# A change to a kernel

A Trainium2 kernel in raw Bass. Each change is traced through the code before it is run; then its result is given, and at the end why.

## The inputs

From the reference program:

~~~python
kernel_name = 'mk_seq_preln_d1_jaxref_r8_f338ad'
_drawn_inputs = setup_inputs
def setup_inputs(seed: int=0):
    np.random.seed(seed)
    _w = jnp.asarray
    def _L0_attn_setup():
        import jax, jax.numpy as jnp
        import numpy as np
        B, S, E, H, D = (4, 256, 128, 16, 64)
        def _large_negative_number(dtype):
            return jnp.asarray(-0.7 * jnp.finfo(dtype).max, dtype=dtype)
        key = jax.random.key(seed)
        k1, k2, k3 = jax.random.split(key, 3)
        x = jax.random.normal(k1, (B, S, E), dtype=jnp.float32)
        qkv_w = jax.random.normal(k2, (E, H, 3 * D), dtype=jnp.float32) * (1.0 / np.sqrt(E))
        qkv_b = jnp.zeros((H, 3 * D), dtype=jnp.float32)
        out_w = jax.random.normal(k3, (H, D, E), dtype=jnp.float32) * (1.0 / np.sqrt(H * D))
        out_b = jnp.zeros((E,), dtype=jnp.float32)
        return {'x': x, 'qkv_w': qkv_w, 'qkv_b': qkv_b, 'out_w': out_w, 'out_b': out_b}
    _L0_attn_in = _L0_attn_setup()
    def _L0_ffn_setup():
        import jax, jax.numpy as jnp
        import numpy as np
        TOP_K = 2
        def _ffn(x, gw, uw, dw):
            return jax.nn.silu(x @ gw.T) * (x @ uw.T) @ dw.T
        key = jax.random.key(seed)
        ks = jax.random.split(key, 8)
        w = lambda k, shape: jax.random.normal(k, shape, jnp.float32) * 0.02
        return dict(x=jax.random.normal(ks[0], (4, 256, 128), jnp.float32), gate_w=w(ks[1], (8, 128)), expert_gate=w(ks[2], (8, 352, 128)), expert_up=w(ks[3], (8, 352, 128)), expert_down=w(ks[4], (8, 128, 352)), shared_gate=w(ks[5], (352, 128)), shared_up=w(ks[6], (352, 128)), shared_down=w(ks[7], (128, 352)))
    _L0_ffn_in = _L0_ffn_setup()
    _d = {'L0_attn_x': _L0_attn_in['x'], 'L0_attn_qkv_w': _L0_attn_in['qkv_w'], 'L0_attn_qkv_b': _L0_attn_in['qkv_b'], 'L0_attn_out_w': _L0_attn_in['out_w'], 'L0_attn_out_b': _L0_attn_in['out_b'], 'L0_ffn_gate_w': _L0_ffn_in['gate_w'], 'L0_ffn_expert_gate': _L0_ffn_in['expert_gate'], 'L0_ffn_expert_up': _L0_ffn_in['expert_up'], 'L0_ffn_expert_down': _L0_ffn_in['expert_down'], 'L0_ffn_shared_gate': _L0_ffn_in['shared_gate'], 'L0_ffn_shared_up': _L0_ffn_in['shared_up'], 'L0_ffn_shared_down': _L0_ffn_in['shared_down']}
    _x0 = _d['L0_attn_x']
    _d['L0_attn_x'] = jax.random.normal(jax.random.fold_in(jax.random.key(seed), 1), (1, 2048, 128), dtype=_x0.dtype)
    del _x0
    return _d
def setup_inputs(seed=0):
    import zlib
    import numpy as np
    out = dict(_drawn_inputs(seed))
    spreads = {'L0_attn_qkv_b': (0.0, 0.1), 'L0_attn_out_b': (0.0, 0.1)}
    factors = {'L0_ffn_gate_w': 8.0,
     'L0_ffn_expert_gate': 8.0,
     'L0_ffn_expert_up': 8.0,
     'L0_ffn_expert_down': 8.0,
     'L0_ffn_shared_gate': 5.962,
     'L0_ffn_shared_up': 5.923,
     'L0_ffn_shared_down': 5.963}
    for name, (base, spread) in spreads.items():
        noise = np.random.default_rng([zlib.crc32(name.encode()), seed]).standard_normal(out[name].shape)
        drawn = base * np.exp(spread * noise) if base else spread * noise
        out[name] = jnp.asarray(drawn.astype(out[name].dtype))
    for name, factor in factors.items():
        out[name] = (out[name] * factor).astype(out[name].dtype)
    return out
~~~

## The kernel

This version passes the check below. Parts that the changes do not touch are left out, as marked.

~~~python
from contextlib import ExitStack
import concourse.bass as bass
from concourse import mybir
F32, F32R = mybir.dt.float32, mybir.dt.float32r
F16, BF16, U32 = mybir.dt.float16, mybir.dt.bfloat16, mybir.dt.uint32
ALU, ACT = mybir.AluOpType, mybir.ActivationFunctionType
AX_X = mybir.AxisListType.X
P = 128
T = 2048
BLK = 512
NB = T // BLK
NT = T // P
H, D = 16, 64
PAIRS = H // 2
# ... lines 15 to 17 left out
PRING, STRING, BGRING = 5, 2, 3
# ... lines 19 to 22 left out
F, FC = 352, 3
EXPERTS = 8
SHARED = EXPERTS
STEPS = NB * FC
HRING, SRING = 3, 2
FLAG = 2
TILES = T * 2 // P + EXPERTS - 1
EARLY = (T - EXPERTS * (P - 1) + P - 1) // P
EW = 2 * 2 * F + 2 * FC * P
XRING, YRING, AHEAD = 12, 12, 2
SKIP = 8192
ROW = P + 1
# ... lines 35 to 39 left out
CHUNKS = 8
V_SLOTS = ((8, 13), (5, 12))
ATT_SLOTS = ((6, 8), (10, 12), (16, 18))
# ... lines 43 to 50 stand in the diff
def ends_block(n):
    b, p = GROUPS[n]
    return p == 2 * b + 1
def max_width(t, c):
    return min(BLK, P * (t + 1) - BLK * c)
# ... lines 56 to 63 left out
    for task in tasks:
# ... lines 65 to 100 left out
        slots = trial
        slots[SHIFT_SLOT].insert(0, ("shift", h + 1))
    return slots
# ... lines 104 to 110 stand in the diff
TASKS = PROLOGUE + [t for slots in SLOTS for slot in slots for t in slot] + TAIL
NUMBER = {t: k for k, t in enumerate(TASKS)}
BG_TOTAL = len(TASKS)
assert len(NUMBER) == BG_TOTAL
def wait(eng, sem, value):
    if not isinstance(value, int) or value > 0:
        eng.wait_ge(sem, value)
def layer_kernel(nc, x_t, qkv_w, qk_bias_in, v_bias, out_w, out_bias, gate_w_t, ffn_w, out_rows):
    ctx = ExitStack()
    with ctx:
# ... lines 121 to 124 left out
        def sem(name):
            return ctx.enter_context(nc.semaphore(name))
# ... lines 127 to 129 left out
        res = sb("res", [P, T], F32)
        xn_hi = sb("xn_hi", [P, T], F32R)
        xn_lo = sb("xn_lo", [P, T], F32R)
        xn = sb("xn", [P, T], F32)
# ... lines 134 to 145 left out
        rstd = sb("rstd", [P, NT], F32)
        attn = sb("attn", [P, NT, ROW], F32)
# ... lines 148 to 159 left out
        ident = sb("ident", [P, P], F32)
# ... lines 161 to 172 left out
        top_w = sb("top_w", [P, NT, 2], F32)
# ... lines 174 to 181 left out
        stats = sb("stats", [P, NT, 6], F32)
        mean_var = sb("mean_var", [P, NT, 2], F32)
# ... lines 184 to 194 left out
        tile_row = sb("tile_row", [P, TILES], U32)
        tile_expert = sb("tile_expert", [P, TILES], U32)
        place_u = sb("place_u", [P, 2, NT], U32)
        masked = [junk[:, k, :] for k in range(BGRING)]
        sq = prob[:, 0:2, :].rearrange("p a b -> p (a b)")
        pflat = prob[:, :, :].rearrange("p a b -> p (a b)")
# ... lines 201 to 207 stand in the diff
        reach = wo_flat[:, 0:P].rearrange("p (e j) -> p e j", e=EXPERTS)
        hot_slot = wo_flat[:, P:2 * P].rearrange("p (r t e) -> p r t e", r=2, e=EXPERTS)
        terms = wo_flat[:, 2 * P:2 * P + 2 * DUMP * EXPERTS].rearrange("p (k i e) -> p k i e", k=2, e=EXPERTS)
# ... lines 211 to 232 left out
        gathered = [v_words[1][:, k * ROW:(k + 1) * ROW] for k in range(XRING)]
        t_x_hi = [xn_hi[:, k * P:(k + 1) * P] for k in range(2)]
        t_x_lo = [xn_hi[:, (2 + k) * P:(3 + k) * P] for k in range(2)]
        y_rows = big[:, 0:2 * T].bitcast(F32).rearrange("p (t r d) -> p t r d", r=2, d=P)
# ... lines 237 to 239 left out
        st = psum("st", [P, STRING, 2, BLK], F32)
        bg = psum("bg", [P, BGRING, BLK], F32)
        pv = psum("pv", [P, BLK], F32)
        pv4 = pv[:, 0:4 * (D + 1)].rearrange("p (j c) -> p j c", c=D + 1)
# ... lines 244 to 249 stand in the diff
        wo_landed, wo_hi_ready, wo_lo_ready = sem("wo_landed"), sem("wo_hi_ready"), sem("wo_lo_ready")
        w_hi_ready, w_lo_ready = sem("w_hi_ready"), sem("w_lo_ready")
# ... lines 252 to 262 left out
        bg_ready, bg_drained = sem("bg_ready"), sem("bg_drained")
        qk_hi_ready, k_hi_landed = sem("qk_hi_ready"), sem("k_hi_landed")
        q_hi_landed = [sem(f"q_hi_landed{b}") for b in range(NB)]
        k_lo_landed = [sem(f"k_lo_landed{b}") for b in range(NB)]
# ... lines 267 to 269 left out
        router, router_exp = sem("router"), sem("router_exp")
        shared_landed = sem("shared_landed")
# ... lines 272 to 278 stand in the diff
        x_scattered = [sem(f"x_scattered{g}") for g in range(2)]
        x_gathered = [sem(f"x_gathered{k}") for k in range(XRING)]
        y_stored = [sem(f"y_stored{k}") for k in range(YRING)]
        t_x_ready, t_x_hi_ready, t_x_lo_ready = sem("t_x_ready"), sem("t_x_hi_ready"), sem("t_x_lo_ready")
        t_gu_ready, t_silu_done, t_h_done, t_turned = sem("t_gu_ready"), sem("t_silu_done"), sem("t_h_done"), sem("t_turned")
# ... lines 284 to 289 stand in the diff
        out_stored = sem("out_stored")
        list_consts = sem("list_consts")
        N_CONST = 5
        def columns(n):
            b, p = GROUPS[n]
            return (256 if p == 2 * b + 1 else 0), BLK
        def blk(b):
            return slice(b * BLK, (b + 1) * BLK)
        def tile(t):
            return slice(t * P, (t + 1) * P)
        def drained(task):
            return NUMBER[task] + 1
# ... lines 302 to 311 left out
        def part_shape(ap, j):
            return ap if j < 2 else ap.rearrange("p (c d) -> p c d", c=FC)
# ... lines 314 to 323 stand in the diff
        @block.sync
        def _(sp):
            def pair_weights(i):
                s = i % 2
                sp.dma_start(w_raw[s][:], qkv_w[:, 2 * i:2 * i + 2, :]).then_inc(w_landed[s], 16)
                sp.dma_start(qk_bias[s][:], qk_bias_in[i, :, :]).then_inc(w_landed[s], 16)
            for b in range(NB):
                sp.dma_start(res[:, blk(b)], x_t[:, blk(b)]).then_inc(x_landed[b], 16)
            pair_weights(0)
            sp.dma_start(wo_all[:], out_w.rearrange("(i p) e -> p i e", p=P)).then_inc(wo_landed, 16)
            sp.dma_start(vb[:], v_bias).then_inc(wo_landed, 16)
            sp.dma_start(obias[:], out_bias).then_inc(small_landed, 16)
            sp.dma_start(gate_w[:], gate_w_t).then_inc(small_landed, 16)
            pair_weights(1)
            sp.dma_start(shared_w[:], ffn_w[SHARED, :, :]).then_inc(shared_landed, 16)
            def spread_head(h):
                s = h % 2
                def copy_q_hi(b):
                    sp.wait_ge(qk_hi_ready, h * NB + b + 1)
# ... lines 343 to 345 left out
                def copy_k_lo(b):
                    sp.wait_ge(q_hi_landed[b], (h + 1) * 32)
                    sp.wait_ge(bg_drained, drained(("qk", h, b)))
# ... lines 349 to 385 left out
            for h in range(H):
                i, s = divmod(h, 2)
                if s == 0 and 0 < i < PAIRS - 1:
                    sp.wait_ge(st_ready, h * NG + 1)
# ... lines 390 to 392 left out
            def expert_weights(e):
                sp.dma_start(experts[:, e, :].bitcast(F32), part_dram[e, :, :]).then_inc(e_landed[e], 16)
            sp.wait_ge(stage_stored, 32 * len(STAGED))
            sp.wait_ge(st_ready, (H - 1) * NG + 1)
            for e in range(3):
                expert_weights(e)
            sp.wait_ge(st_ready, H * NG)
            for e in range(3, EXPERTS):
                expert_weights(e)
            for i in range(TILES):
                if i == 0:
                    sp.wait_ge(table_ready, 1)
                    sp.wait_ge(x_scattered[0], 16 * NT)
                if i == EARLY:
                    sp.wait_ge(table_ready, 2)
                    sp.wait_ge(x_scattered[1], 16 * NT)
                if i >= XRING:
                    j = i - XRING
                    sp.wait_ge(y_stored[j % YRING], 16 * (j // YRING + 1))
                row = sp.value_load(tile_row[0:1, i:i + 1], min_val=0, max_val=CAP_ROWS - P)
                sp.dma_start(gathered[i % XRING], row_dram[bass.ds(row, P), :]).then_inc(x_gathered[i % XRING], 16)
            for k in range(YRING):
                sp.wait_ge(y_stored[k], 16 * len(range(k, TILES, YRING)))
            for c in range(CHUNKS):
# ... lines 417 to 422 stand in the diff
        @block.gpsimd
        def _(pool):
            nc.gpsimd.memset(ones_mean[:], 1.0 / P).then_inc(ones_ready, 1)
            nc.gpsimd.memset(ident[:], 0.0).then_inc(pool_self, 1)
            pool.wait_ge(pool_self, 1)
            nc.gpsimd.affine_select(out=ident[:], in_=ident[:], compare_op=ALU.not_equal, fill=1.0, base=0,
# ... lines 429 to 525 left out
        def _(act):
# ... lines 527 to 544 left out
            def second_copy(b):
                rows_done(act, b)
                t = slice(4 * b, 4 * b + 4)
                nc.scalar.copy(second[:, t, 0:P], attn[:, t, 0:P]).then_inc(second_ready, 1)
# ... lines 549 to 557 left out
            def split_pair_weights(i):
                act.wait_ge(w_landed[i % 2], (i // 2 + 1) * 32)
                nc.scalar.copy(w_hi[i % 2], w_raw[i % 2][:, :, 0:2 * D]).then_inc(w_hi_ready, 1)
            def split_out_weights(i):
                act.wait_ge(wo_landed, 32)
                nc.scalar.copy(wo_hi[i % 2], wo_all[:, i, :]).then_inc(wo_hi_ready, 1)
            def exps(h, n):
# ... lines 565 to 567 left out
                wait(act, p_used, G - PRING + 1)
# ... lines 569 to 574 left out
            nc.scalar.copy(ident_b[:], ident[:]).then_inc(consts, 1)
            act.wait_ge(masks_ready, 2)
            nc.scalar.copy(mask_cols_b[:], mask_cols[:]).then_inc(consts, 1)
# ... lines 578 to 582 left out
            for h in range(H):
                i, s = divmod(h, 2)
                for n in range(NG):
                    exps(h, n)
                    if n in STAGE_SLOTS and 0 <= 2 * (h - STAGE_FROM) < len(STAGED):
                        stage_high(2 * (h - STAGE_FROM) + STAGE_SLOTS.index(n))
                    if n == SPLIT_SLOT and s == 0 and i + 1 < PAIRS:
# ... lines 590 to 599 stand in the diff
            silu_of(0)
            second_copy(0)
            silu_of(1)
# ... lines 603 to 625 stand in the diff
                nc.scalar.copy(t_h_hi[i % 2], bg[:, i % 2, 0:FC * P]).then_inc(t_h_hi_ready, 1)
            def tile_y_low(i):
# ... lines 628 to 634 stand in the diff
                if i < TILES:
                    act.wait_ge(t_gu_ready, i + 1)
                    nc.scalar.activation(t_silu[i % 2], st[:, i % 2, 0, 0:F], ACT.Silu).then_inc(t_silu_done, 1)
                if 1 <= i <= TILES:
                    tile_h_hi(i - 1)
                if i + AHEAD < TILES:
                    tile_x_hi(i + AHEAD)
# ... lines 642 to 647 stand in the diff
                dve.wait_ge(ln_spread, b + 1)
                nc.vector.tensor_tensor(xn[:, blk(b)], xn[:, blk(b)], mean_bank[b], ALU.mult).then_inc(xn_ready, 1)
                if b:
# ... lines 651 to 655 left out
            def first_norm():
# ... lines 657 to 666 left out
                normal(NB - 1)
                low_part(NB - 1)
            steps = [0]
            def own(ins):
# ... lines 671 to 677 stand in the diff
                own(nc.vector.tensor_scalar(variance, mean_var[:, t, 1], EPS, None, ALU.add))
                own(nc.vector.tensor_scalar(halved.bitcast(U32), variance.bitcast(U32), 1, None, ALU.logical_shift_right))
                own(nc.vector.tensor_copy(copy, halved.bitcast(U32)))
                own(nc.vector.tensor_scalar(newton[:, 0, 0:n].bitcast(U32), copy, -1.0, float(RSQRT_SEED),
                                            ALU.mult, ALU.add))
                own(nc.vector.tensor_scalar(var_half[:, 0:n], variance, -0.5, None, ALU.mult))
                y, square = newton[:, 0, 0:n], halved
                for k, constant in enumerate(RSQRT_STEPS):
                    other = y
                    if scratch is not None:
                        other = copy
                        own(nc.vector.tensor_copy(copy, y))
                    own(nc.vector.tensor_tensor(square, other, y, ALU.mult))
                    own(nc.vector.tensor_tensor(square, square, var_half[:, 0:n], ALU.mult))
                    out = newton[:, 1, 0:n] if k == 0 else rstd[:, t]
                    last = nc.vector.scalar_tensor_tensor(out=out, in0=square, scalar=constant, in1=y, op0=ALU.add,
# ... lines 694 to 699 stand in the diff
                for t in range(4 * b, 4 * b + 4):
                    last = nc.vector.tensor_scalar(out[:, t, 0:P], source[:, tile(t % 4)], mean_var[:, t, 0:1],
                                                   rstd[:, t:t + 1], ALU.subtract, ALU.mult)
                return last
            def router_top(g, bank):
                t = tiles_of(g)
                logits = bank[:, 0:8 * EXPERTS].rearrange("p (t e) -> p t e", e=EXPERTS)
# ... lines 707 to 726 left out
                nc.vector.tensor_tensor(lg[:, t, 0:EXPERTS], logits, top[:, t, 0:1].broadcast_to([P, 8, EXPERTS]),
                                        ALU.subtract).then_inc(bg_drained, 1)
# ... lines 729 to 777 left out
            def early_tiles():
                tiles_counted(0, ALU.is_ge, 1)
                own(nc.vector.tensor_scalar(step, n_tiles, -float(P), float(T), ALU.mult, ALU.add))
                running_ends()
# ... lines 782 to 796 left out
            def background_task(task):
                k = NUMBER[task]
                bank = bg[:, k % BGRING]
# ... lines 800 to 811 left out
                elif task[0] == "v":
# ... lines 813 to 816 left out
                    nc.vector.tensor_tensor(v_quad(i % 2, q, D + 1, VW), quad, v_quad(i % 2, q, 0, D), ALU.subtract
                                            ).then_inc(bg_drained, 1)
                elif task[0] == "max":
                    h, t, c = task[1:]
                    width = max_width(t, c)
                    if c == t // 4:
                        nc.vector.tensor_tensor_reduce(
                            masked[k % BGRING][:, 0:width], bank[:, 0:width], mask_wide[:, BLK - width:BLK], 1.0,
                            -3.0e38, ALU.add, ALU.max, row_max[:, t, c:c + 1]).then_inc(bg_drained, 1)
                    else:
                        nc.vector.tensor_reduce(row_max[:, t, c:c + 1], bank, AX_X, ALU.max).then_inc(bg_drained, 1)
                    if (t, c) == (NT - 1, NB - 1):
                        dve.wait_ge(bg_drained, k + 1)
                        nc.vector.tensor_reduce(neg_max[:], row_max[:], AX_X, ALU.max, negate=True
                                                ).then_inc(neg_max_ready, 1)
                elif task[0] == "shift":
                    wait(dve, shift_landed, task[1] * 16)
                    nc.vector.tensor_copy(shift_row[:], bank[0:NT, 0:P]).then_inc(bg_drained, 1)
                elif task[0] == "att_t":
                    i, b = task[1:]
                    if i == PAIRS - 1:
                        nc.vector.tensor_copy(att_whole, bank).then_inc(bg_drained, 1)
                        return
                    nc.vector.tensor_copy(att_hi, bank).then_inc(att_hi_ready, 1)
                    dve.wait_ge(att_hi_ready, i * NB + b + 1)
                    nc.vector.tensor_tensor(att_lo, bank, att_hi, ALU.subtract).then_inc(bg_drained, 1)
# ... lines 843 to 873 stand in the diff
                elif task[0] == "logits":
                    router_top(task[1], bank)
                elif task[0] == "ranks":
                    places(task[1], bank)
            def normalise(h, n):
# ... lines 879 to 883 left out
                nc.vector.tensor_tensor(attn[:, 4 * b:4 * b + 4, s * D:(s + 1) * D], pv4[:, :, 0:D],
                                        rden[:, B % 2].broadcast_to([P, 4, D]), ALU.mult).then_inc(attn_ready, 1)
# ... lines 886 to 890 left out
            nc.vector.tensor_tensor(res_bias[:], pv[:, 256:257], obias[:], ALU.add).then_inc(res_bias_ready, 1)
# ... lines 892 to 896 left out
            for h in range(H):
                for n in range(NG):
# ... lines 899 to 903 left out
                    if h == 1 and n == 0:
                        dve.wait_ge(list_consts, 5)
                        nc.vector.tensor_copy(attn[:, :, P:P + 1].bitcast(U32), ids[:, 0]).then_inc(ids_ready, 1)
                    if h == H - 1 and n == 3:
                        nc.vector.tensor_copy(second[:, :, P:P + 1].bitcast(U32), ids[:, 1]).then_inc(ids_ready, 1)
            normalise(H - 1, NG - 1)
            def hidden(q):
                dve.wait_ge(silu_done, q + 1)
                wait(dve, down_done, q - HRING + 1)
                nc.vector.tensor_tensor(h32[q % HRING], silu[q % SRING], st[:, q % 2, 1, :], ALU.mult
                                        ).then_inc(h_ready, 1)
# ... lines 915 to 932 stand in the diff
            background_task(("ranks", 1))
            hidden(7)
# ... lines 935 to 948 stand in the diff
                nc.vector.tensor_tensor(t_h_lo[i % 2], bg[:, i % 2, 0:FC * P], t_h_hi[i % 2], ALU.subtract
                                        ).then_inc(t_h_lo_ready, 1)
            def tile_y(i):
                dve.wait_ge(t_y_low_ready, i + 1)
                wait(dve, y_stored[i % YRING], 16 * (i // YRING))
# ... lines 954 to 959 stand in the diff
                    nc.vector.tensor_tensor(t_h32[i % 2], t_silu[i % 2], st[:, i % 2, 1, 0:F], ALU.mult
                                            ).then_inc(t_h_done, 1)
                if 1 <= i <= TILES:
                    tile_h_lo(i - 1)
                if i + AHEAD < TILES:
                    tile_x_lo(i + AHEAD)
                if i >= 2:
                    tile_y(i - 2)
                if i == 2:
                    table(EARLY, TILES - EARLY)
# ... lines 970 to 986 stand in the diff
                nc.tensor.matmul(out, w_hi_ap, x_hi_ap, start=start, stop=False, skip_group_check=skip)
                nc.tensor.matmul(out, w_hi_ap, x_lo_ap, start=False, stop=False, skip_group_check=skip)
                return nc.tensor.matmul(out, w_lo_ap, x_hi_ap, start=False, stop=stop, skip_group_check=skip)
            def first_norm():
                for b in range(NB):
# ... lines 992 to 994 left out
                for b in range(NB):
                    pe.wait_ge(ln_sq, b + 1)
                    for t in range(4):
                        mm = nc.tensor.matmul(y_bank[b][:, t:t + 1], sq[:, tile(4 * b + t)], ones_mean[:, 0:1],
                                              start=True, stop=True)
                    mm.then_inc(ln_var, 1)
                for b in range(NB):
                    pe.wait_ge(ln_rstd, b + 1)
                    for t in range(4 * b, 4 * b + 4):
                        mm = nc.tensor.matmul(mean_bank[b][:, tile(t % 4)], rstd[:, t:t + 1].broadcast_to([P, P]),
                                              ident[:], start=True, stop=True)
                    mm.then_inc(ln_spread, 1)
            def background_task(task):
                k = NUMBER[task]
                bank = bg[:, k % BGRING]
                wait(pe, bg_drained, k - BGRING + 1)
                if task[0] == "qk":
# ... lines 1012 to 1015 left out
                    mm3(bank, w_hi[ws][:, s], w_lo[ws][:, s], xn_hi[:, blk(b)], xn_lo[:, blk(b)], True, True
                        ).then_inc(bg_ready, 1)
                elif task[0] == "v":
                    i, q = task[1:]
                    pe.wait_ge(w_landed[i % 2], (i // 2 + 1) * 32)
                    for r in range(4):
                        mm = nc.tensor.matmul(bank[:, tile(r)], xn[:, tile(4 * q + r)], w_raw[i % 2][:, :, 2 * D:3 * D],
                                              start=True, stop=True)
                    mm.then_inc(bg_ready, 1)
                elif task[0] == "max":
# ... lines 1026 to 1031 left out
                    mm = nc.tensor.matmul(bank[:, 0:width], q_hihi[s][:, tile(t)],
                                          k_lohi[s][:, c * BLK:c * BLK + width], start=True, stop=True)
                    mm.then_inc(bg_ready, 1)
                elif task[0] == "shift":
                    pe.wait_ge(neg_max_ready, task[1] + 1)
                    nc.tensor.transpose(bank[0:NT, 0:P], neg_max[:], ident[:]).then_inc(bg_ready, 1)
                elif task[0] == "att_t":
                    i, b = task[1:]
                    pe.wait_ge(attn_ready, (i * 2 + 1) * NB + b + 1)
                    for r in range(4):
                        mm = nc.tensor.transpose(bank[:, tile(r)], attn[:, 4 * b + r, 0:P], ident[:])
                    mm.then_inc(bg_ready, 1)
                elif task[0] == "att_y":
                    i, b = task[1:]
                    pe.wait_ge(bg_drained, drained(("att_t", i, b)))
                    if i == PAIRS - 1:
                        nc.tensor.matmul(bank, wo_all[:, i, :], att_whole, start=True, stop=True).then_inc(bg_ready, 1)
                        return
                    pe.wait_ge(wo_lo_ready, i + 1)
# ... lines 1051 to 1057 stand in the diff
                    for t in range(4):
                        mm = nc.tensor.transpose(bank[:, tile(t)], res[:, tile(4 * b + t)], ident[:])
                    mm.then_inc(bg_ready, 1)
                elif task[0] == "rows_t":
                    b = task[1]
                    rows_done(pe, b)
                    for t in range(4):
                        mm = nc.tensor.transpose(bank[:, tile(t)], attn[:, 4 * b + t, 0:P], ident[:])
                    mm.then_inc(bg_ready, 1)
                elif task[0] == "logits":
                    g = task[1]
                    pe.wait_ge(bg_drained, drained(("rows_t", 2 * g + 1)))
                    for t in range(8):
                        mm = nc.tensor.matmul(bank[:, t * EXPERTS:(t + 1) * EXPERTS], xn[:, tile(8 * g + t)], gate_w[:],
                                              start=True, stop=True)
                    mm.then_inc(bg_ready, 1)
                elif task[0] == "ranks":
# ... lines 1075 to 1078 left out
                    ranks = bank[:, 0:8 * EXPERTS].rearrange("p (t e) -> p t e", e=EXPERTS)
                    nc.tensor.matmul(ranks, tri[:], chosen[:, t], start=True, stop=False, skip_group_check=True)
                    if g:
                        nc.tensor.matmul(ranks, ones[:], chosen_sum[:, 0:1].broadcast_to([P, 8, EXPERTS]),
                                         start=False, stop=False, skip_group_check=True)
                    for k in range(7):
                        nc.tensor.matmul(ranks[:, k + 1:8], ones[:], chosen[:, 8 * g + k:8 * g + k + 1].broadcast_to(
# ... lines 1086 to 1097 stand in the diff
                lo, hi = columns(n)
                if k == 0:
                    wait(pe, exp_done, G - STRING + 1)
# ... lines 1101 to 1110 left out
                mm = nc.tensor.matmul(out, k_hi_one[s][0:D + 1, tile(kt)], q_lo_shift[s][0:D + 1, q],
                                      start=False, stop=not diagonal)
                if k == 1 and not diagonal:
                    mm.then_inc(st_ready, 1)
            def masks(n):
# ... lines 1116 to 1118 left out
                for k in range(2):
                    j = 2 * p + k - 4 * b
                    mm = nc.tensor.matmul(st[:, n % STRING, k, tile(j)], ident_b[:], mask_cols_b[:],
                                          start=False, stop=True)
                mm.then_inc(st_ready, 1)
            def p_times_v(h, n, k):
# ... lines 1125 to 1134 left out
                for j in range(max(0, kt - 4 * b), 4):
# ... lines 1136 to 1141 left out
                    mm = nc.tensor.matmul(out, p_lo[:, n % PRING, cols], v[:, 0:D + 1],
# ... lines 1143 to 1148 left out
            for i in range(PAIRS):
                mm = nc.tensor.matmul(pv[:, 256:257], wo_all[:, i, :], vb[:, i:i + 1],
# ... lines 1151 to 1178 left out
            def down(q):
                b, c = divmod(q, FC)
                pe.wait_ge(h_ready, q + 1)
                if c == 0:
                    wait(pe, shared_summed, b)
                    pe.wait_ge(attn_ready, H * NB)
                nc.tensor.matmul(pv[:, :], shared_w[:, (2 * FC + c) * P:(2 * FC + c + 1) * P], h32[q % HRING], start=(c == 0),
                                 stop=(c == FC - 1)).then_inc(down_done, 1)
            def gate_up_shared(q):
# ... lines 1188 to 1190 left out
                wait(pe, h_ready, q - 1)
                if c == 0:
                    pe.wait_ge(bg_drained, drained(("rows_t", b)))
# ... lines 1194 to 1200 left out
            background_task(("att_y", PAIRS - 1, 3))
            gate_up_shared(2)
            background_task(("turn", 3))
            down(0)
            gate_up_shared(3)
# ... lines 1206 to 1213 stand in the diff
            background_task(("logits", 1))
            down(5)
            gate_up_shared(6)
# ... lines 1217 to 1239 stand in the diff
                if i < 2:
                    pe.wait_ge(h_ready, STEPS)
                w_hi_e = gu_hi[:, bass.ds(e, 1), :].rearrange("p o c -> p (o c)")
                w_lo_e = gu_lo[:, bass.ds(e, 1), :].rearrange("p o c -> p (o c)")
                g, u = st[:, i % 2, 0, 0:F], st[:, i % 2, 1, 0:F]
# ... lines 1245 to 1249 left out
                nc.tensor.matmul(u, t_x_lo[i % 2], w_hi_e[:, F:2 * F], start=False, stop=True).then_inc(t_gu_ready, 1)
            def turn_hidden(i):
                pe.wait_ge(t_h_done, i + 1)
                wait(pe, t_h_lo_ready, i - 1)
                if i < 2:
                    pe.wait_ge(bg_drained, BG_TOTAL)
                for c in range(FC):
                    k = min(P, F - c * P)
                    mm = nc.tensor.transpose(bg[0:k, i % 2, tile(c)], t_h32[i % 2][:, c * P:c * P + k], ident[:])
                mm.then_inc(t_turned, 1)
            def tile_down(i, e):
                pe.wait_ge(t_h_lo_ready, i + 1)
                wait(pe, t_y_ready, i)
                both = down_parts[:, bass.ds(e, 1), :, :, :].rearrange("p o c k d -> p (o c k d)")
                for c in range(FC):
                    k = min(P, F - c * P)
                    nc.tensor.matmul(t_y_bank, t_h_hi[i % 2][0:k, tile(c)], both[0:k, 2 * c * P:2 * (c + 1) * P],
                                     start=(c == 0), stop=False, skip_group_check=True)
                for c in range(FC):
                    k = min(P, F - c * P)
                    mm = nc.tensor.matmul(t_y_bank[:, 0:P], t_h_lo[i % 2][0:k, tile(c)],
# ... lines 1271 to 1284 stand in the diff
                if 1 <= i <= TILES:
                    turn_hidden(i - 1)
                if i + AHEAD == EARLY:
                    pe.wait_ge(table_ready, 2)
                if i + AHEAD < TILES:
                    expert[i + AHEAD] = pe.value_load(tile_expert[0:1, i + AHEAD:i + AHEAD + 1], min_val=0,
                                                      max_val=EXPERTS - 1)
# ... lines 1292 to 1297 stand in the diff
    import numpy as np
    import concourse.bacc as bacc
    from concourse.bass_utils import run_bass_kernel_spmd
    def rows(*parts):
# ... lines 1302 to 1331 left out
~~~

## The check

Each version is built for the chip and then run in the instruction-level simulator with its race detector on. The run must end, and the outputs must be finite and agree with the reference within bounds. A version can fail by a data race, a semaphore race, a deadlock, NaN or inf, wrong values, a read of memory that it has not written, or a refusal by the build. The simulator fills memory that was never written with NaN and refuses most reads of bytes that still belong to an earlier tile.

## Change 1, to the kernel above

~~~diff
--- before.py
+++ after.py
@@ -43,8 +43,8 @@
 ATT_LAST = (4, 6)
 LAST_HEAD = {5: [("att_t", PAIRS - 1, 0)], 6: [("att_y", PAIRS - 1, 0)], 7: [("turn", 0)],
              9: [("att_t", PAIRS - 1, 1), ("rows_t", 0)], 10: [("att_y", PAIRS - 1, 1)], 11: [("turn", 1)],
-             13: [("rows_t", 1)], 15: [("att_t", PAIRS - 1, 2)], 16: [("logits", 0)], 17: [("att_y", PAIRS - 1, 2)],
-             18: [("ranks", 0)], 19: [("turn", 2)]}
+             13: [("rows_t", 1)], 15: [("att_t", PAIRS - 1, 2)], 16: [("logits", 0)], 18: [("ranks", 0), ("att_y", PAIRS - 1, 2)],
+             19: [("turn", 2)]}
 STAGE_SLOTS = (9, 15)
 MAX_FROM, MAX_TO, SHIFT_SLOT = 4, 18, 18
 SPLIT_SLOT = 5
@@ -104,7 +104,7 @@
 PROLOGUE = [("qk", 0, b) for b in range(NB)]
 PROLOGUE += [("v", 0, q) for q in range(4)] + max_tasks(0) + [("shift", 0)]
 TAIL = [("att_t", PAIRS - 1, 3), ("att_y", PAIRS - 1, 3), ("turn", 3), ("rows_t", 2), ("rows_t", 3), ("logits", 1),
-        ("ranks", 1), ("base", 0), ("base", 1), ("base", 2), ("base", 3)]
+        ("ranks", 1)]
 STAGED = [(e, j) for e in range(EXPERTS) for j in range(3)]
 STAGE_FROM = 1
 SLOTS = [background(h) for h in range(H)]
@@ -201,7 +201,7 @@
         v_words = [v[:].bitcast(F32) for v in v_flat]
         low_words = p_lo[:, :, :].rearrange("p a b -> p (a b)").bitcast(F32)
         high_words = p_hi[:, :, :].rearrange("p a b -> p (a b)").bitcast(F32)
-        att_whole, x_rows = xn[:, 3 * BLK:4 * BLK], xn[:, 2 * BLK:3 * BLK]
+        att_whole = xn[:, 3 * BLK:4 * BLK]
         second = v_words[0][:, 0:NT * ROW].rearrange("p (t c) -> p t c", c=ROW)
         wo_flat = wo_all[:, :, :].rearrange("p i e -> p (i e)")
         wr_flat = [w[:, :, :].rearrange("p s c -> p (s c)") for w in w_raw]
@@ -244,6 +244,12 @@
         mean_bank = [st[:, b // 2, b % 2, :] for b in range(NB)]
         y_bank = [bg[:, 0, :], bg[:, 1, :], bg[:, 2, :], pv[:, :]]
         t_y_bank = bg[:, 2, 0:2 * P]
+        t_x_bank = [bg[:, 0, 0:P], bg[:, 1, 0:P], pv[:, 0:P]]
+        odd_bank = [st[:, 1, 0, :], st[:, 1, 1, :], bg[:, 0, :], pv[:, :]]
+        def sum_bank(t):
+            c = t // 2
+            return odd_bank[c % 4][:, tile(c // 4)] if t % 2 else st[:, 0, c // 4, tile(c % 4)]
+        weight_diag = xn[:, :].rearrange("p (r t d) -> p r t d", r=2, d=P)
         x_landed = [sem(f"x_landed{b}") for b in range(NB)]
         small_landed = sem("small_landed")
         w_landed = [sem(f"w_landed{s}") for s in range(2)]
@@ -272,7 +278,7 @@
         stage_landed, stage_hi_ready, stage_lo_ready = sem("stage_landed"), sem("stage_hi_ready"), sem("stage_lo_ready")
         stage_stored, fill_ready, filled = sem("stage_stored"), sem("fill_ready"), sem("filled")
         e_landed = [sem(f"e_landed{e}") for e in range(EXPERTS)]
-        ln_stats, ln_rows, ids_ready = sem("ln_stats"), sem("ln_rows"), sem("ids_ready")
+        ln_stats, ids_ready = sem("ln_stats"), sem("ids_ready")
         second_ready, res_added = sem("second_ready"), sem("res_added")
         hot_ready, places_ready = sem("hot_ready"), sem("places_ready")
         table_ready, shared_summed = sem("table_ready"), sem("shared_summed")
@@ -284,6 +290,7 @@
         t_h_hi_ready, t_h_lo_ready, t_down_done, t_y_ready = sem("t_h_hi_ready"), sem("t_h_lo_ready"), sem("t_down_done"), sem("t_y_ready")
         t_y_low_ready = sem("t_y_low_ready")
         y_landed, y_added, out_ready = [sem(f"y_landed{c}") for c in range(CHUNKS)], sem("y_added"), sem("out_ready")
+        base_turned, diag_ready, y_summed, odd_ready = sem("base_turned"), sem("diag_ready"), sem("y_summed"), sem("odd_ready")
         gu_ready, silu_done, h_ready = sem("gu_ready"), sem("silu_done"), sem("h_ready")
         down_done = sem("down_done")
         lg_ready = sem("lg_ready")
@@ -314,10 +321,7 @@
         def tiles_of(g):
             return slice(8 * g, 8 * g + 8)
         def rows_done(eng, b):
-            if b == 2:
-                eng.wait_ge(ln_rows, 1)
-            else:
-                eng.wait_ge(bg_drained, drained(("turn", b)))
+            eng.wait_ge(bg_drained, drained(("turn", b)))
         def chunk(c):
             return slice(c * NT // CHUNKS, (c + 1) * NT // CHUNKS)
         block = ctx.enter_context(nc.Block())
@@ -417,6 +421,7 @@
                 sp.dma_start(y_rows[:, chunk(c)], y_back[:, chunk(c)]).then_inc(y_landed[c], 16)
             for c in range(CHUNKS):
                 sp.wait_ge(out_ready, c + 1)
+                sp.wait_ge(odd_ready, c + 1)
                 sp.dma_start(out_view[:, chunk(c), :], res[:, :].rearrange("p (t d) -> p t d", d=P)[:, chunk(c), :]
                              ).then_inc(out_stored, 16)
             sp.wait_ge(out_stored, 16 * CHUNKS)
@@ -590,10 +595,6 @@
                         split_pair_weights(i + 1)
                     if n == SPLIT_SLOT and s == 1 and i + 1 < PAIRS - 1:
                         split_out_weights(i + 1)
-            def base_copy(b):
-                act.wait_ge(bg_drained, NUMBER["base", b])
-                act.wait_ge(bg_ready, drained(("base", b)))
-                nc.scalar.copy(res[:, blk(b)], bg[:, NUMBER["base", b] % BGRING, :]).then_inc(bg_drained, 1)
             def silu_of(q):
                 act.wait_ge(gu_ready, q + 1)
                 nc.scalar.activation(silu[q % SRING], st[:, q % 2, 0, :], ACT.Silu).then_inc(silu_done, 1)
@@ -603,23 +604,18 @@
             second_copy(1)
             silu_of(2)
             silu_of(3)
+            second_copy(2)
             silu_of(4)
             turned_xn_copy(2)
+            silu_of(5)
             turned_xn_copy(3)
-            silu_of(5)
-            second_copy(2)
             second_copy(3)
-            for q in range(6, 10):
+            for q in range(6, STEPS):
                 silu_of(q)
-            base_copy(0)
-            silu_of(10)
-            base_copy(1)
-            silu_of(11)
-            base_copy(2)
             def tile_x_hi(i):
                 act.wait_ge(t_x_ready, i + 1)
                 wait(act, t_gu_ready, i - 1)
-                nc.scalar.copy(t_x_hi[i % 2], pv[:, 0:P]).then_inc(t_x_hi_ready, 1)
+                nc.scalar.copy(t_x_hi[i % 2], t_x_bank[min(i, 2)]).then_inc(t_x_hi_ready, 1)
             def tile_h_hi(i):
                 act.wait_ge(t_turned, i + 1)
                 wait(act, t_down_done, i - 1)
@@ -628,7 +624,6 @@
                 act.wait_ge(t_down_done, i + 1)
                 wait(act, t_y_ready, i - 1)
                 nc.scalar.copy(t_y_low[i % 2], t_y_bank[:, P:2 * P]).then_inc(t_y_low_ready, 1)
-            base_copy(3)
             tile_x_hi(0)
             tile_x_hi(1)
             for i in range(TILES + 2):
@@ -642,6 +637,12 @@
                 if i >= 2:
                     tile_y_low(i - 2)
             router_exps()
+            rows = res[:, :].rearrange("p (t d) -> p t d", d=P)
+            act.wait_ge(base_turned, 1)
+            for c in range(CHUNKS):
+                t = 2 * c + 1
+                act.wait_ge(y_summed, c + 1)
+                nc.scalar.copy(rows[:, t], sum_bank(t)).then_inc(odd_ready, 1)
         @block.vector
         def _(dve):
             def normal(b):
@@ -671,7 +672,15 @@
                 steps[0] += 1
                 ins.then_inc(router, 1)
                 dve.wait_ge(router, steps[0])
-            def inverse_deviation(t0, n, scratch):
+            def statistics(b, bank):
+                for t in range(4):
+                    last = nc.vector.bn_stats(stats[:, 4 * b + t, :], bank[:, tile(t)])
+                last.then_inc(ln_stats, 1)
+                dve.wait_ge(ln_stats, b + 1)
+                for t in range(4 * b, 4 * b + 4):
+                    last = nc.vector.bn_aggr(mean_var[:, t, :], stats[:, t, :])
+                own(last)
+            def inverse_deviation(t0, n, scratch, between=None):
                 t = slice(t0, t0 + n)
                 aside = [newton[:, 2 + k, 0:n] if scratch is None else scratch[:, 8 * k:8 * k + n] for k in range(3)]
                 variance, halved, copy = aside
@@ -694,6 +703,8 @@
                                                           op1=ALU.mult)
                     if k == 0:
                         own(last)
+                        if between:
+                            between()
                     y = out
                 return last
             def rows_of(out, source, b):
@@ -843,31 +854,17 @@
                 elif task[0] == "att_y":
                     i, b = task[1:]
                     added = nc.vector.tensor_tensor(res[:, blk(b)], res[:, blk(b)], bank, ALU.add)
-                    if i == PAIRS - 1 and b < 2:
+                    if i == PAIRS - 1 and b < 3:
                         added.then_inc(res_added, 1)
                     else:
                         added.then_inc(bg_drained, 1)
                 elif task[0] == "turn":
                     b = task[1]
-                    for t in range(4):
-                        last = nc.vector.bn_stats(stats[:, 4 * b + t, :], bank[:, tile(t)])
-                    last.then_inc(ln_stats, 1)
-                    dve.wait_ge(ln_stats, b + 1)
-                    for t in range(4 * b, 4 * b + 4):
-                        last = nc.vector.bn_aggr(mean_var[:, t, :], stats[:, t, :])
-                    own(last)
-                    if b < 2:
-                        att = ("att_y", PAIRS - 1, b)
-                        inverse_deviation(4 * b, 4, bg[:, NUMBER[att] % BGRING]).then_inc(bg_drained, 1)
-                        dve.wait_ge(bg_drained, drained(att))
-                        rows_of(attn, bank, b).then_inc(bg_drained, 1)
-                    elif b == 2:
-                        nc.vector.tensor_copy(x_rows, bank).then_inc(bg_drained, 1)
-                    else:
-                        dve.wait_ge(bg_drained, drained(("turn", 2)))
-                        own(inverse_deviation(8, 8, None))
-                        rows_of(attn, x_rows, 2).then_inc(ln_rows, 1)
-                        rows_of(attn, bank, 3).then_inc(bg_drained, 1)
+                    statistics(b, bank)
+                    att = ("att_y", PAIRS - 1, b)
+                    inverse_deviation(4 * b, 4, bg[:, NUMBER[att] % BGRING]).then_inc(bg_drained, 1)
+                    dve.wait_ge(bg_drained, drained(att))
+                    rows_of(attn, bank, b).then_inc(bg_drained, 1)
                 elif task[0] == "rows_t":
                     b = task[1]
                     nc.vector.tensor_copy(xn[:, blk(b)], bank).then_inc(bg_drained, 1)
@@ -915,18 +912,23 @@
             def base_sum(b):
                 dve.wait_ge(down_done, FC * (b + 1))
                 nc.vector.tensor_tensor(res[:, blk(b)], res[:, blk(b)], pv[:, :], ALU.add).then_inc(shared_summed, 1)
+            def last_norm():
+                bank = bg[:, NUMBER["turn", 3] % BGRING]
+                dve.wait_ge(bg_ready, drained(("turn", 3)))
+                statistics(3, bank)
+                hidden(2)
+                own(inverse_deviation(12, 4, None, lambda: hidden(3)))
+                rows_of(attn, bank, 3).then_inc(bg_drained, 1)
             background_task(("att_t", PAIRS - 1, 3))
             hidden(0)
             background_task(("att_y", PAIRS - 1, 3))
             hidden(1)
-            background_task(("turn", 3))
-            hidden(2)
-            hidden(3)
-            early_tiles()
+            last_norm()
             hidden(4)
             base_sum(0)
+            early_tiles()
+            hidden(5)
             table(0, EARLY)
-            hidden(5)
             background_task(("logits", 1))
             hidden(6)
             base_sum(1)
@@ -935,14 +937,13 @@
             early_taken()
             hidden(8)
             hidden(9)
+            base_sum(2)
+            hidden(10)
             late_tiles()
-            hidden(10)
-            base_sum(2)
             hidden(11)
-            base_sum(3)
             def tile_x_lo(i):
                 dve.wait_ge(t_x_hi_ready, i + 1)
-                nc.vector.tensor_tensor(t_x_lo[i % 2], pv[:, 0:P], t_x_hi[i % 2], ALU.subtract
+                nc.vector.tensor_tensor(t_x_lo[i % 2], t_x_bank[min(i, 2)], t_x_hi[i % 2], ALU.subtract
                                         ).then_inc(t_x_lo_ready, 1)
             def tile_h_lo(i):
                 dve.wait_ge(t_h_hi_ready, i + 1)
@@ -954,6 +955,7 @@
                 nc.vector.tensor_tensor(t_y[i % YRING], t_y_bank[:, 0:P], t_y_low[i % 2], ALU.add).then_inc(t_y_ready, 1)
             tile_x_lo(0)
             tile_x_lo(1)
+            base_sum(3)
             for i in range(TILES + 2):
                 if i < TILES:
                     dve.wait_ge(t_silu_done, i + 1)
@@ -970,17 +972,20 @@
                 if i == 3:
                     top_differences()
             router_weights()
+            for r in range(2):
+                nc.vector.tensor_tensor(
+                    weight_diag[:, r], ident[:].rearrange("p (o d) -> p o d", o=1).broadcast_to([P, NT // 2, P]),
+                    top_w[:, 1:NT:2, r:r + 1].broadcast_to([P, NT // 2, P]), ALU.mult).then_inc(diag_ready, 1)
             rows = res[:, :].rearrange("p (t d) -> p t d", d=P)
+            dve.wait_ge(base_turned, 1)
             for c in range(CHUNKS):
                 dve.wait_ge(y_landed[c], 16)
-                for r in range(2):
-                    for t in range(NT)[chunk(c)]:
-                        last = nc.vector.scalar_tensor_tensor(out=rows[:, t], in0=y_rows[:, t, r, :], scalar=top_w[:, t, r:r + 1],
-                                                              in1=rows[:, t], op0=ALU.mult, op1=ALU.add)
-                    if r == 0:
-                        last.then_inc(y_added, 1)
-                        dve.wait_ge(y_added, c + 1)
-                last.then_inc(out_ready, 1)
+                t = 2 * c
+                nc.vector.scalar_tensor_tensor(out=rows[:, t], in0=y_rows[:, t, 0, :], scalar=top_w[:, t, 0:1],
+                                               in1=sum_bank(t), op0=ALU.mult, op1=ALU.add).then_inc(y_added, 1)
+                dve.wait_ge(y_added, c + 1)
+                nc.vector.scalar_tensor_tensor(out=rows[:, t], in0=y_rows[:, t, 1, :], scalar=top_w[:, t, 1:2],
+                                               in1=rows[:, t], op0=ALU.mult, op1=ALU.add).then_inc(out_ready, 1)
         @block.tensor
         def _(pe):
             def mm3(out, w_hi_ap, w_lo_ap, x_hi_ap, x_lo_ap, start, stop, skip=False):
@@ -1051,7 +1056,7 @@
                     mm3(bank, wo_hi[i % 2], wo_lo[i % 2], att_hi, att_lo, True, True).then_inc(bg_ready, 1)
                 elif task[0] == "turn":
                     b = task[1]
-                    if b < 2:
+                    if b < 3:
                         pe.wait_ge(res_added, b + 1)
                     else:
                         pe.wait_ge(bg_drained, drained(("att_y", PAIRS - 1, b)))
@@ -1086,12 +1091,6 @@
                             [P, 7 - k, EXPERTS]), start=False, stop=(k == 6), skip_group_check=True)
                     nc.tensor.matmul(bank[:, 8 * EXPERTS:9 * EXPERTS], ones[:], chosen_sum[:, g], start=True, stop=True,
                                      skip_group_check=True).then_inc(bg_ready, 1)
-                elif task[0] == "base":
-                    b = task[1]
-                    pe.wait_ge(shared_summed, b + 1)
-                    for t in range(4):
-                        mm = nc.tensor.transpose(bank[:, tile(t)], res[:, tile(4 * b + t)], ident[:])
-                    mm.then_inc(bg_ready, 1)
             def scores(h, n, k):
                 G, s = h * NG + n, h % 2
                 b, p = GROUPS[n]
@@ -1206,8 +1205,8 @@
             down(1)
             gate_up_shared(4)
             down(2)
+            background_task(("rows_t", 2))
             gate_up_shared(5)
-            background_task(("rows_t", 2))
             background_task(("rows_t", 3))
             down(3)
             down(4)
@@ -1217,23 +1216,20 @@
             gate_up_shared(7)
             background_task(("ranks", 1))
             down(6)
-            background_task(("base", 0))
             gate_up_shared(8)
             down(7)
-            background_task(("base", 1))
             gate_up_shared(9)
             down(8)
             gate_up_shared(10)
             down(9)
-            background_task(("base", 2))
             gate_up_shared(11)
             down(10)
-            down(11)
-            background_task(("base", 3))
             def tile_x(i):
                 pe.wait_ge(x_gathered[i % XRING], 16 * (i // XRING + 1))
-                wait(pe, t_x_lo_ready, i)
-                nc.tensor.transpose(pv[:, 0:P], gathered[i % XRING][:, 0:P], ident[:]).then_inc(t_x_ready, 1)
+                if i >= AHEAD:
+                    pe.wait_ge(shared_summed, NB)
+                    pe.wait_ge(t_x_lo_ready, i)
+                nc.tensor.transpose(t_x_bank[min(i, 2)], gathered[i % XRING][:, 0:P], ident[:]).then_inc(t_x_ready, 1)
             def gate_up(i, e):
                 pe.wait_ge(t_x_lo_ready, i + 1)
                 wait(pe, t_h_done, i - 1)
@@ -1271,14 +1267,15 @@
                                           both[0:k, 2 * c * P:(2 * c + 1) * P],
                                           start=False, stop=(c == FC - 1), skip_group_check=True)
                 mm.then_inc(t_down_done, 1)
-            for e in range(EXPERTS):
-                pe.wait_ge(e_landed[e], 16)
-            pe.wait_ge(shared_summed, NB)
             pe.wait_ge(table_ready, 1)
+            pe.wait_ge(bg_drained, BG_TOTAL)
             expert = {}
             for i in range(AHEAD):
                 expert[i] = pe.value_load(tile_expert[0:1, i:i + 1], min_val=0, max_val=EXPERTS - 1)
                 tile_x(i)
+            down(11)
+            for e in range(EXPERTS):
+                pe.wait_ge(e_landed[e], 16)
             for i in range(TILES + 2):
                 if i < TILES:
                     gate_up(i, expert[i])
@@ -1292,6 +1289,22 @@
                     tile_x(i + AHEAD)
                 if i >= 2:
                     tile_down(i - 2, expert.pop(i - 2))
+            pe.wait_ge(t_h_done, TILES)
+            pe.wait_ge(t_h_lo_ready, TILES)
+            pe.wait_ge(t_x_lo_ready, TILES)
+            for t in range(NT):
+                mm = nc.tensor.matmul(sum_bank(t), res[:, tile(t)], ident[:], start=(t % 2 == 0 or t < 8),
+                                      stop=(t % 2 == 0), skip_group_check=True)
+            mm.then_inc(base_turned, 1)
+            pe.wait_ge(diag_ready, 2)
+            for c in range(CHUNKS):
+                t = 2 * c + 1
+                pe.wait_ge(y_landed[c], 16)
+                wait(pe, odd_ready, c - 3)
+                nc.tensor.matmul(sum_bank(t), weight_diag[:, 0, c], y_rows[:, t, 0, :], start=False, stop=False,
+                                 skip_group_check=True)
+                nc.tensor.matmul(sum_bank(t), weight_diag[:, 1, c], y_rows[:, t, 1, :], start=False, stop=True,
+                                 skip_group_check=True).then_inc(y_summed, 1)
 def kernel(L0_attn_x, L0_attn_qkv_w, L0_attn_qkv_b, L0_attn_out_w, L0_attn_out_b, L0_ffn_gate_w,
            L0_ffn_expert_gate, L0_ffn_expert_up, L0_ffn_expert_down, L0_ffn_shared_gate, L0_ffn_shared_up,
            L0_ffn_shared_down):
~~~

### Trace

1. Hunks in order.
 - `LAST_HEAD`: `att_y 2` moves to slot 18 behind `ranks 0`; `turn 2` stays at 19.
 - `TAIL` loses four `base` tasks.
 - `x_rows` goes. `t_x_bank`, `odd_bank`, `sum_bank` and `weight_diag` (over `xn`) are new.
 - Semaphores: minus `ln_rows`, plus `base_turned`, `diag_ready`, `y_summed`, `odd_ready`.
 - `rows_done` is uniform; SP also waits on `odd_ready`.
 - ACT: `base_copy` goes, copies are reordered, an odd-row copy loop is added.
 - DVE: `statistics`, `between`, `last_norm`, a new tail order, `weight_diag` writes, even rows only.
 - PE: `turn` waits `res_added` for b<3; `base` goes; `tile_x(0)` and `tile_x(1)` precede `down(11)`; final sums on PE.

2. `bg_drained` order for `att_y 2`, `turn 2`. With r = number of `ranks 0`, `att_y 2` is r+1 and `turn 2` is r+2. DVE `att_y 2` now increments `res_added` (to 3), and PE `turn` waits `res_added >= 3`. `inverse_deviation(8, 4, bank of att_y)` then increments for `att_y`, and `rows_of` for `turn`. Does another task increment between? The last head has no later shift, and the two are adjacent, so the increments stay in task order. The scratch bank (r+1)%3 differs from (r+2)%3, and its next writer, `att_y 3` at r+4, waits for r+2 drained. Closed.

3. Are the rows right? `rows_of(attn, bank, 2)` overwrites `attn` tiles 8 to 11. Their reader, `att_t 2`, ran at slot 15 and `att_y 2` waits for its drain. `rstd` is ordered by `dve.wait_ge(bg_drained, drained(att))`.

4. `last_norm`: it waits `bg_ready` for `turn 3`; `ln_stats` reaches 4 on b=3. `hidden(3)` runs between Newton steps, after `own(last)`; it touches `h32`, `silu` and `st`, not `newton`. The final `own` precedes `rows_of`, which gives the single `turn 3` increment.

5. Can ACT drain `rows_t 2` before `turn 3` drains? With a = `att_t 3`, PE's own ring wait for `rows_t 2` (a+3) is only bg_drained >= a+1, so its data may be ready early. The lines of `turned_xn_copy` are left out, so its guard is not visible. Formerly `ln_rows` was incremented before the `turn 3` drain too, so the same overlap had to be ordered there; the diff leaves those lines alone. No printed line shows a new race.

6. Deadlock in the tail. `hidden(3)` needs `down_done` 1; PE issues `down(0)` right after `turn 3`. `hidden(4)` needs `down(1)`, behind `gate_up_shared(3)`, which needs `h_ready` 2. `base_sum(0)` needs `down(2)`, behind `gate_up_shared(4)` (`h_ready` 3, from `hidden(2)`). `rows_t 3` waits for `turn 3`, which DVE drains before `hidden(4)`. `down(3)` needs `shared_summed` 1, after `hidden(4)`. `logits 1` needs ACT's `turned_xn_copy(3)`, behind `silu_of(5)`, whose gate-up PE issued before `rows_t 3`. Later: `base_sum(2)` needs `down(8)`, which needs `hidden(8)`; `hidden(10)` needs `gate_up_shared(10)` with `h_ready` 9; `down(9)` needs `base_sum(2)`. No cycle.

7. Start of the expert tiles. PE waits `table_ready` 1 and `bg_drained` BG_TOTAL, whose last increment is `ranks 1`, drained by DVE before `hidden(7)`. `tile_x(0)` writes bg bank 0 and `tile_x(1)` bank 1, so no wait is needed between them. `down(11)` needs `hidden(11)`, which precedes `tile_x_lo(0)` and needs only `down_done` 9. `base_sum(3)` follows `tile_x_lo(1)`, whose chain is `t_x_ready` then ACT after `silu_of(11)`. The gathers wait on `table(0, EARLY)` and the first scatters, issued from earlier work; the pool's scatter lines are left out. No printed wait leads back to `down(11)`.

8. Does `pv` collide? `tile_x(2)` is the first tile in `pv`; it waits `shared_summed` 4, so `base_sum(3)` has read, and `t_x_lo_ready` 2. `tile_x(3)` waits 3, a middle one i. `turn_hidden(0)` rewrites bg 0: PE waited `t_x_lo_ready` 1 in `gate_up(0)`, and DVE's read follows ACT's. Bank 1 closes likewise through `gate_up(1)`.

9. `min(i, 2)` gives writer and both readers the same bank. `t_x_hi[0]` is rewritten for i=2 after `t_gu_ready` 1. Writing `xn_hi` space before `down(11)` is harmless to that matmul, which reads `shared_w` and `h32`.

10. Final PSUM banks. PE waits for `t_h_done`, `t_h_lo_ready` and `t_x_lo_ready` at TILES, so reads of `st`, bg 0, bg 1 and `pv` are over; ACT's reads precede those DVE increments. bg 2, still in use by `tile_y`, is not in any sum bank.

11. Flags. Even t: c=0..7 fill `st[:, 0, 0]` and `st[:, 0, 1]`, four tiles each. Each `start=True` clears bits of the bank but not data, as the Trainium skill's PSUM page states, and no accumulation follows there. Odd t=1,3,5,7 start in four different banks at columns 0:128. t=9 goes to bank `st[:, 1, 0]`, columns 128:256, `start=False`: its bits were cleared by t=1 and so it overwrites. t=15 does the same in `pv`. The later diagonal matmuls find bits set and add. Could stale bits remain at columns 128:256? The t<8 start clears the whole bank on all quadrants. Closed.

12. Values. `res[:, tile(t)].T @ ident` is tokens by features, as the removed transposes gave. `weight_diag[:, r, c]` is ident times `top_w[:, 2c+1, r]`: `1:NT:2` has 8 entries, and 2 x 8 x 128 = 2048 fills `xn`. Diagonal times `y_rows[:, t, r]` scales each token row. Sum matches the old formula.

13. Who still reads `xn` when DVE overwrites it? Logits and the shared gate-ups have completed, since DVE consumed their results in `router_top` and `hidden(11)`. Aliases in left-out lines cannot be judged. `top_w` comes from `router_weights`, whose body is left out; the old reader's `y_landed` wait did not order that DVE write either, so no printed line opens this.

14. Final overlap. `base_turned` rides on the last in-order matmul; ACT and DVE wait for it before overwriting `res`. At c=4 PE waits `odd_ready` 1, so bank 0 was copied by ACT; at c=7 it waits 4. ACT reads an odd bank while PE writes another, and DVE reads only the even banks. DVE takes one PSUM input per instruction. SP waits for `out_ready` and `odd_ready` at c+1; chunk c is tiles 2c and 2c+1, covering both writers.

15. Weighing: the riskiest new access is accumulation into the odd banks, closed by `start=(t % 2 == 0 or t < 8)` and `wait(pe, odd_ready, c - 3)`. What remains rests on unseen aliases of `xn` and unseen guards on ACT. A pass is forecast.

Verdict before the run: it passes the check (chance of passing: 83 in 100).

### Result

The version passed the check. It also gave the right result on a Trainium2 chip.

## Why change 1 passed

A near version failed with a data race:

~~~text
RaceCondition: Single-core race (core 0)
READ(rstd) without proper synchronization with prior op WRITE(rstd) which is DVE instruction #1455, but this READ is only synchronized with DVE instructions through #1454.
Prior Instruction I-6623 : DVE TensorScalarPtr wait:S[router]>=45 out=[dt.float32@rstd_set+8:[[16, 128], [1, 4]]] in=[dt.float32@bg_set+1032:[[1536, 128], [1, 4]], 1.5000006, dt.float32@newton_set+8:[[40, 128], [1, 4]]] op0=AluOpType.add reverse0=False op1=AluOpType.mult reverse1=False apply_transpose=False is_tensor_scalar_addr=False is_scalar_tensor_tensor=True is_tensor_tensor_scan=False negate_second_output=False  update:S[bg_drained]++1
[cut]
~~~

From that version to this one:

~~~diff
--- before.py
+++ after.py
@@ -44,6 +44,6 @@
 LAST_HEAD = {5: [("att_t", PAIRS - 1, 0)], 6: [("att_y", PAIRS - 1, 0)], 7: [("turn", 0)],
              9: [("att_t", PAIRS - 1, 1), ("rows_t", 0)], 10: [("att_y", PAIRS - 1, 1)], 11: [("turn", 1)],
-             13: [("rows_t", 1)], 15: [("att_t", PAIRS - 1, 2)], 16: [("logits", 0)], 17: [("att_y", PAIRS - 1, 2)],
-             18: [("ranks", 0)], 19: [("turn", 2)]}
+             13: [("rows_t", 1)], 15: [("att_t", PAIRS - 1, 2)], 16: [("logits", 0)], 18: [("ranks", 0), ("att_y", PAIRS - 1, 2)],
+             19: [("turn", 2)]}
 STAGE_SLOTS = (9, 15)
 MAX_FROM, MAX_TO, SHIFT_SLOT = 4, 18, 18
@@ -246,6 +246,8 @@
         t_y_bank = bg[:, 2, 0:2 * P]
         t_x_bank = [bg[:, 0, 0:P], bg[:, 1, 0:P], pv[:, 0:P]]
+        odd_bank = [st[:, 1, 0, :], st[:, 1, 1, :], bg[:, 0, :], pv[:, :]]
         def sum_bank(t):
-            return st[:, t % 2, t // 8, tile(t // 2 % 4)]
+            c = t // 2
+            return odd_bank[c % 4][:, tile(c // 4)] if t % 2 else st[:, 0, c // 4, tile(c % 4)]
         weight_diag = xn[:, :].rearrange("p (r t d) -> p r t d", r=2, d=P)
         x_landed = [sem(f"x_landed{b}") for b in range(NB)]
@@ -1289,7 +1291,9 @@
                     tile_down(i - 2, expert.pop(i - 2))
             pe.wait_ge(t_h_done, TILES)
+            pe.wait_ge(t_h_lo_ready, TILES)
+            pe.wait_ge(t_x_lo_ready, TILES)
             for t in range(NT):
-                mm = nc.tensor.matmul(sum_bank(t), res[:, tile(t)], ident[:], start=True, stop=(t % 2 == 0),
-                                      skip_group_check=True)
+                mm = nc.tensor.matmul(sum_bank(t), res[:, tile(t)], ident[:], start=(t % 2 == 0 or t < 8),
+                                      stop=(t % 2 == 0), skip_group_check=True)
             mm.then_inc(base_turned, 1)
             pe.wait_ge(diag_ready, 2)
@@ -1297,4 +1301,5 @@
                 t = 2 * c + 1
                 pe.wait_ge(y_landed[c], 16)
+                wait(pe, odd_ready, c - 3)
                 nc.tensor.matmul(sum_bank(t), weight_diag[:, 0, c], y_rows[:, t, 0, :], start=False, stop=False,
                                  skip_group_check=True)
~~~

The most fragile place is the deferred increment of `att_y 2`. That task now updates only `res_added`; its `bg_drained` count comes later, from `inverse_deviation(4 * b, 4, ...).then_inc(bg_drained, 1)` inside `turn 2`, and `dve.wait_ge(bg_drained, drained(att))` must be met by that increment alone.

`18: [("ranks", 0), ("att_y", PAIRS - 1, 2)]` ensures it. With `ranks 0` numbered r, `att_y 2` is r+1, so `drained(att)` is r+2. When `turn 2` starts, tasks 0 to r have given r+1, and only the `rstd` write makes r+2.

The near version had `att_y 2` (A) at slot 17, `ranks 0` (A+1) at 18. `ranks 0` incremented first, so the count was already A+1 = `drained(att)` and the wait held nothing back. The message fits: the write goes to `rstd_set+8`, four columns (tiles 8 to 11, b=2), reads `bg_set+1032` (bank 2, column 8, the scratch) and carries `update:S[bg_drained]++1`. The reader is cut off; likely it is the first `rows_of` instruction, which takes `rstd[:, t:t + 1]` as scalar.

The deciding rule, from the Trainium skill's VectorE page and the message: program order on VectorE does not make a read after write safe. Without the wait, that page measured stale per-partition scalars. The near version on a chip: not run.

The trace in hindsight. The forecast was right. Step 2 decided it: it gave `att_y 2` and `turn 2` adjacent numbers and asked "Does another task increment between?", which is the near version's fault exactly.

Step 7 is false in "needs only `down_done` 9": `hidden(11)` also runs `dve.wait_ge(silu_done, q + 1)`, that is 12. That chain leads to `gate_up_shared(11)`, issued before `down(11)`, so no cycle follows.

Steps 5, 7 and 13 rested on left-out lines: the guard in `turned_xn_copy`, the pool's scatters, other aliases of `xn`, and the body of `router_weights`. The pass shows no race there in the simulator, and the chip result was right. Step 15 ranked the odd banks as riskiest; the run shown points to step 2's place.

To carry over. When a task's increment of a shared counting semaphore is deferred into a later task, check that no task numbered between the two increments it first, since that count can satisfy the wait meant for the deferred one.
